# Graph attention layer and two adjacency-weighted graph layers with layer norms

A Trainium2 kernel in raw Bass, and a series of changes to it. Each change is traced through the code, then its result is given.

The kernel works through units of 256 node rows in a software pipeline: iteration `i` runs the attention stage A on unit `i`, stage E on unit `i - 1` and stage F on unit `i - 2`. The first and last iterations are unrolled and the middle ones run in a `Fori` loop, with one instruction stream each for the sync, tensor, scalar, GpSimd and vector queues. Operands are split into a high and a low half so that three partial products replace one product, and eight PSUM banks are shared by the fills of all stages. Every cross-queue order is a semaphore count: `COUNTS` gives the increments per unit, `due` turns them into thresholds, and `wait_bank` makes a fill wait for the last reader of its bank. Buffers such as `x_ln`, `x_res` and `u_s` exist once per stage and are refilled for the next unit only behind such waits.

## The inputs

The reference program's inputs, by name, type and shape:

~~~text
x: float32 [128, 64, 384]
adj: float32 [128, 64, 64]
L0_gnn_Wq: float32 [384, 384]
L0_gnn_bq: float32 [384]
L0_gnn_Wk: float32 [384, 384]
L0_gnn_bk: float32 [384]
L0_gnn_Wv: float32 [384, 384]
L0_gnn_bv: float32 [384]
L0_gnn_beta: float32 []
L1_gnn_Wl: float32 [2, 384, 384]
L1_gnn_bl: float32 [2, 384]
L1_gnn_Ws: float32 [2, 384, 384]
L1_gnn_bs: float32 [2, 384]
L1_gnn_Wr: float32 [2, 384, 384]
L1_gnn_br: float32 [2, 384]
L1_gnn_ln_w: float32 [2, 384]
L1_gnn_ln_b: float32 [2, 384]
~~~

## The kernel

This version passes the check below. Parts that the changes do not touch are left out, as marked.

~~~python
from contextlib import ExitStack
import concourse.bass as bass
from concourse import mybir
ALU = mybir.AluOpType
ACT = mybir.ActivationFunctionType
F32 = mybir.dt.float32
F32R = mybir.dt.float32r
F16 = mybir.dt.float16
AX_X = mybir.AxisListType.X
P = 128
N = 64
G = P // N
T = 2
UN = T * P
UG = T * G
D = 384
C = D // P
H = 12
HD = D // H
HC = H // C
PAIRS = H // 2
BP = PAIRS // 2
VC = HD + 1
BANK = 512
LN_EPS = (1e-5, 1e-5, 1e-12, 1e-12)
MASKED = -9000000000000000.0
WQ, WK, WV = 0, 1, 2
def wround(r, which):
    return 3 + 3 * r + which
FILLS = (
# ... lines 31 to 37 left out
PER = {}
for _g, _k in FILLS:
    PER[_g] = PER.get(_g, 0) + 1
LAG = {"QK": 0, "V": 0, "S": 0, "P": 0, "O": 0, "TA": -1,
       "TE": 1, "UE": 1, "DE": 1, "AE": 1, "CE": 1,
       "TF": 2, "UF": 2, "DF": 2, "AF": 2, "CF": 2}
def banks():
    out, n = {}, 0
    for fill in FILLS:
        if fill[0] == "AF":
            out[fill] = (n + 4) % 8
        else:
            out[fill] = n % 8
            n += 1
    return out
BANK_OF = banks()
COUNTS = {
    "x_in": 16, "xres_in": 16, "adj0_in": 32, "adjE_in": 16, "adjF_in": 16,
    "qx_moved": 16 * HC, "x1_aged": 16, "x1_moved": 16, "stored": 16,
    "q_hi": 6, "tA_hi": 2, "tA_full": 2, "tE_hi": 2, "tF_hi": 3, "tF_full": 3, "v_hi": 2,
    "u_hhE": 2, "u_hhF": 2, "expE": 1, "expF": 1, "d_hiE": 4, "d_hiF": 4,
    "a_hiE": 1, "a_hiF": 1, "exp0": 2, "p_hi": 8,
    "q_lo": 6, "tE_lo": 2, "v_lo": 2, "a_loE": 1, "a_loF": 1, "d_fullE": 4, "d_fullF": 4, "hsE": 2, "hsF": 2,
    "u_sumE": 2, "u_sumF": 2, "u_maxE": 1, "u_maxF": 1, "u_subE": 1, "u_subF": 1,
    "esumE": 1, "esumF": 1, "easumE": 1, "easumF": 1, "denE": 1, "denF": 1, "rdenE": 1, "rdenF": 1,
    "attnE": 1, "attnF": 1, "diagE": 1, "diagF": 1,
    "s_t": 1, "madd": 1, "s_sum": 4, "s_max": 2, "p_lo": 8, "osum": 2, "o_ready": 2,
    "c_readyE": 2, "c_readyF": 2, "yg": 2, "yb": 2, "zE": 2, "z0": 2, "z1": 2, "out_ready": 2,
    "stats0": 2, "stats1": 2, "statsE": 2, "statsF": 2,
    "neg_mean0": 1, "neg_mean1": 1, "neg_meanE": 1, "mv0": 2, "mv1": 2, "mvE": 2, "mvF": 2, "ve0": 1, "ve1": 1, "veE": 1, "veF": 1,
    "d_loE": 4, "d_loF": 4, "tF_lo": 3, "tA_lo": 2, "eaE": 1, "eaF": 1, "deE": 1, "deF": 1, "maskedE": 2, "maskedF": 2,
    "shift0": 1, "shift1": 1, "shiftE": 1, "rstd0": 1, "rstd1": 1, "rstdE": 1, "rstdF": 1,
    "xb": 1, "s_sub": 2, "x1": 2,
}
def build(nc, x, adj, weights, cols, rows, biases, beta, out):
    U = x.shape[0] // UG
    ctx = ExitStack()
    with ctx:
        def sb(name, shape, dt=F32):
            return ctx.enter_context(nc.sbuf_tensor(name, shape, dt))
        w_hi = sb("w_hi", [P, 9, C, D], F32R)
        w_lo = sb("w_lo", [P, 9, C, D], F32R)
        param_cols = sb("param_cols", [P, 4, C])
# ... lines 81 to 83 left out
        ident = sb("ident", [P, P])
        eye = sb("eye", [P, N])
        later = sb("later", [P, P])
        earlier = sb("earlier", [P, P])
        half_power = sb("half_power", [P, T])
        x_ln = sb("x_ln", [P, T, D])
        x_res = sb("x_res", [P, T, D])
        adj0 = sb("adj0", [P, UG, N])
# ... lines 92 to 129 left out
        def chunks_of(*bufs):
            return [b[:, k * D:(k + 1) * D] for b in bufs for k in range(b.shape[1] // D)]
# ... lines 132 to 136 left out
        bank = [ctx.enter_context(nc.psum_tensor(f"bank{b}", [P, BANK], F32)) for b in range(8)]
        sem = {n: ctx.enter_context(nc.semaphore(n)) for n in COUNTS}
        filled = {g: ctx.enter_context(nc.semaphore(f"filled_{g}")) for g in PER}
        const_in = ctx.enter_context(nc.semaphore("const_in"))
        w_in = [ctx.enter_context(nc.semaphore(f"w_in{n}")) for n in range(9)]
        bias_in = ctx.enter_context(nc.semaphore("bias_in"))
        w_hi_done = ctx.enter_context(nc.semaphore("w_hi_done"))
        w_lo_done = ctx.enter_context(nc.semaphore("w_lo_done"))
        pool_const = ctx.enter_context(nc.semaphore("pool_const"))
        zeroed = ctx.enter_context(nc.semaphore("zeroed"))
        dve_const = ctx.enter_context(nc.semaphore("dve_const"))
        def live(u):
            return not isinstance(u, int) or 0 <= u < U
        def is_first(u):
            return isinstance(u, int) and u == 0
        def due(name, u, k=None):
            return u * COUNTS[name] + (COUNTS[name] if k is None else k)
        def nth(g, u, k):
            return u * PER[g] + k + 1
        def ps(g, k):
            return bank[BANK_OF[g, k]]
        def wait_bank(pe, i, g, k):
            at = FILLS.index((g, k))
            mine = BANK_OF[g, k]
            earlier_fills = [(f, 0) for f in reversed(FILLS[:at])]
            for back in (1, 2, 3):
                earlier_fills += [(f, back) for f in reversed(FILLS)]
            for (pg, pk), back in earlier_fills:
                u = i - back - LAG[pg]
                if BANK_OF[pg, pk] == mine and live(u):
                    name, k_read = last_read(pg, pk)
                    pe.wait_ge(sem[name], due(name, u, k_read))
                    return
        def last_read(g, k):
            return {
                "QK": ("q_lo", 2 * k + 2), "V": ("v_lo", k + 1), "S": ("s_sum", k + 1),
                "P": ("p_lo", 2 * k + 2), "O": ("o_ready", k + 1), "TF": ("tF_hi", 2 + k),
                "TE": ("tE_lo", k + 1), "TA": ("tA_hi", k + 1),
                "U" + g[1:]: ("u_sum" + g[1:], 2), "A" + g[1:]: ("a_lo" + g[1:], 1),
                "D" + g[1:]: ("hs" + g[1:], k // 3 + 1) if k % 3 == 1 else ("d_full" + g[1:], 2 * (k // 3) + (k % 3) // 2 + 1),
                "C" + g[1:]: ("c_ready" + g[1:], k + 1),
            }[g]
        block = ctx.enter_context(nc.Block())
        SPECIAL_FIRST = range(-1, 3)
        LOOP = (3, U - 2)
        SPECIAL_LAST = range(U - 2, U + 3)
        def iterations(eng, body):
            for i in SPECIAL_FIRST:
                body(i)
            with eng.Fori(*LOOP) as i:
                body(i)
            for i in SPECIAL_LAST:
                body(i)
        @block.sync
        def _(sp):
            def x_rows(u):
                return x.rearrange("b n d -> (b n) d")[bass.ds(u * UN, UN), :].rearrange("(t p) d -> p t d", p=P)
            def adj_rows(u):
                return adj.rearrange("b i j -> (b i) j")[bass.ds(u * UN, UN), :].rearrange("(t p) j -> p t j", p=P)
            def load_adj0(u):
                src = adj[bass.ds(u * UG, UG), :, :].rearrange("g q k -> q g k")
                for h in range(2):
                    sp.dma_start(adj0[h * N:(h + 1) * N, :, :], src).then_inc(sem["adj0_in"], 16)
            sp.dma_start(x_ln[:, :, :], x_rows(0)).then_inc(sem["x_in"], 16)
            def load_weight(n):
                for c in range(C):
                    sp.dma_start(w_landing[n][c], weights[n, c * P:(c + 1) * P, :]).then_inc(w_in[n], 16)
            for n in range(6):
                load_weight(n)
                if n == 1:
                    sp.dma_start(param_cols[:, :, :], cols).then_inc(const_in, 16)
                    sp.dma_start(param_rows[:, :, :].rearrange("p a d -> p (a d)"),
                                 rows.partition_broadcast(P)).then_inc(const_in, 16)
                    sp.dma_start(beta_col[:, :], beta.partition_broadcast(P)).then_inc(const_in, 16)
                if n == 2:
                    sp.dma_start(x_res[:, :, :], x_rows(0)).then_inc(sem["xres_in"], 16)
                    load_adj0(0)
            sp.dma_start(bias_rows[:, :, :].rearrange("p n d -> p (n d)"), biases.rearrange("n d -> (n d)")
                         .partition_broadcast(P)).then_inc(bias_in, 16)
            def body(i):
# ... lines 217 to 245 left out
                if live(u + 1) and live(u):
                    sp.wait_ge(sem["x1_aged"], due("x1_aged", u))
                    sp.wait_ge(sem["z1"], due("z1", u))
                    sp.dma_start(x_res[:, :, :], x_rows(u + 1)).then_inc(sem["xres_in"], 16)
                if live(i - 1):
                    if live(i - 2):
                        sp.wait_ge(sem["eaF"], due("eaF", i - 2))
                    sp.dma_start(adjs["F"][:, :, :], adj_rows(i - 1)).then_inc(sem["adjF_in"], 16)
                if live(i):
                    if live(i - 1):
                        sp.wait_ge(sem["eaE"], due("eaE", i - 1))
                    sp.dma_start(adjs["E"][:, :, :], adj_rows(i)).then_inc(sem["adjE_in"], 16)
                if live(i + 1) and live(i):
                    sp.wait_ge(sem["madd"], due("madd", i))
                    load_adj0(i + 1)
                if live(i + 2):
                    sp.wait_ge(filled["TA"], nth("TA", i + 1, 1))
                    sp.dma_start(x_ln[:, :, :], x_rows(i + 2)).then_inc(sem["x_in"], 16)
            iterations(sp, body)
            sp.wait_ge(sem["stored"], due("stored", U - 1))
        @block.tensor
        def _(pe):
            def transposes(i, g, stage_, src, u):
                for b, chunks in enumerate(((0, 1), (2,))):
                    wait_bank(pe, i, g, b)
                    for c in chunks:
                        for t in range(T):
                            col = (c - chunks[0]) * UN + t * P
                            last = nc.tensor.transpose(ps(g, b)[:, col:col + P], src[:, t, c * P:(c + 1) * P], ident[:, :])
                    last.then_inc(filled[g], 1)
            def project(out_ap, w, m, h_, node0, nodes, finish=None):
                n = 0
                for c in range(C):
                    for wh, hh in ((w_lo, 0), (w_hi, 1), (w_hi, 0)):
                        last = nc.tensor.matmul(out_ap, wh[:, w, c, m * P:(m + 1) * P], h_[:, c, hh, node0:node0 + nodes],
                                                start=(n == 0), stop=(n == 3 * C - 1))
                        n += 1
                return last
            def dense(out_ap, w, h_, t):
                n = 0
                for c in range(C):
                    for hh, wh in ((1, w_hi), (0, w_lo), (0, w_hi)):
                        last = nc.tensor.matmul(out_ap, h_[:, c, hh, t * P:(t + 1) * P], wh[:, w, c, :],
                                                start=(n == 0), stop=(n == 3 * C - 1))
                        n += 1
                return last
            def similarity(i, g, stage_):
                wait_bank(pe, i, g, 0)
                h_ = hT[stage_]
                for t in range(T):
                    tile = slice(t * P, (t + 1) * P)
                    both = ps(g, 0)[:, t * 2 * P:(t + 1) * 2 * P]
                    cross = ps(g, 0)[:, t * 2 * P + P:(t + 1) * 2 * P]
                    for c in range(C):
                        nc.tensor.matmul(both, h_[:, c, 0, tile], h_[:, c, :, tile], start=(c == 0), stop=False)
                        last = nc.tensor.matmul(cross, h_[:, c, 1, tile], h_[:, c, 0, tile], start=False, stop=(c == C - 1))
                last.then_inc(filled[g], 1)
            def weigh(i, g, stage_, r, t):
                for which in range(3):
                    wait_bank(pe, i, g, 3 * t + which)
                    dense(ps(g, 3 * t + which)[:, 0:D], wround(r, which), hT[stage_], t)\
                        .then_inc(filled[g], 1)
            def flip_attention(i, g, stage_, u):
                wait_bank(pe, i, g, 0)
                pe.wait_ge(sem["attn" + stage_], due("attn" + stage_, u))
                for t in range(T):
                    last = nc.tensor.transpose(ps(g, 0)[:, t * P:(t + 1) * P],
                                               attn[stage_][:, t, :, :].rearrange("p g j -> p (g j)"), ident[:, :])
                last.then_inc(filled[g], 1)
# ... lines 315 to 345 left out
            def flip_probabilities(i, u):
                for t in range(T):
                    pe.wait_ge(sem["exp0"], due("exp0", u, t + 1))
                    for b in range(2):
                        wait_bank(pe, i, "P", 2 * t + b)
                        for pp in range(BP):
                            last = nc.tensor.transpose(ps("P", 2 * t + b)[:, pp * P:(pp + 1) * P],
                                                       s[:, t, BP * b + pp, :], ident[:, :])
                        last.then_inc(filled["P"], 1)
            def attend(i, u):
                pe.wait_ge(sem["v_lo"], due("v_lo", u))
                for t in range(T):
                    wait_bank(pe, i, "O", t)
                    pe.wait_ge(sem["p_lo"], due("p_lo", u, 4 * (t + 1)))
                    for h in range(H):
                        for n, (ph, vh) in enumerate(((1, 0), (0, 1), (0, 0))):
                            last = nc.tensor.matmul(ps("O", t)[:, h * VC:(h + 1) * VC],
                                                    px[ph][:, t, h, :, :].rearrange("p g q -> p (g q)"),
                                                    v_half[vh][:, t, h, :], start=(n == 0), stop=(n == 2))
                    last.then_inc(filled["O"], 1)
            def body(i):
                u0, uE, uF = i, i - 1, i - 2
                if live(u0):
                    if is_first(u0):
                        pe.wait_ge(w_lo_done, 3 * C)
                    pe.wait_ge(sem["tA_lo"], due("tA_lo", u0))
                    for b in range(3):
                        wait_bank(pe, i, "QK", b)
# ... lines 374 to 391 left out
                if live(uF):
                    pe.wait_ge(sem["tF_lo"], due("tF_lo", uF))
                    pe.wait_ge(sem["tF_hi"], due("tF_hi", uF))
                    similarity(i, "UF", "F")
# ... lines 396 to 423 left out
        def _(act):
            def split_weights(which):
                for n in which:
                    act.wait_ge(w_in[n], 16 * C)
                    for c in range(C):
                        nc.scalar.copy(w_hi[:, n, c, :], w_landing[n][c]).then_inc(w_hi_done, 1)
            split_weights(range(2))
            def norm_apply(which, u, dst, src, name):
                act.wait_ge(sem["shift" + which], due("shift" + which, u))
                act.wait_ge(sem["rstd" + which], due("rstd" + which, u))
                for t in range(T):
                    nc.scalar.activation(dst[:, t, :], src[:, t, :], ACT.Identity, bias=shift[which][:, t:t + 1],
                                         scale=rstd[which][:, t:t + 1]).then_inc(sem[name], 1)
            def relu_hi(g, stage_, u, hi_name):
                for b, chunks in enumerate(((0, 1), (2,))):
                    act.wait_ge(filled[g], nth(g, u, b))
                    nc.scalar.activation(hT[stage_][:, chunks[0]:chunks[-1] + 1, 0, :],
                                         ps(g, b)[:, 0:len(chunks) * UN].rearrange("p (c n) -> p c n", n=UN),
                                         ACT.Relu).then_inc(sem[hi_name], 1)
            def weigh_hi(stage_, u, t):
                if stage_ == "E" and live(u - 1):
                    act.wait_ge(filled["CF"], nth("CF", u - 1, t))
                for side in range(2):
                    act.wait_ge(sem["d_full" + stage_], due("d_full" + stage_, u, 2 * t + side + 1))
                    nc.scalar.copy(d_half[:, t, side, 0, :], d_full[:, side, :])\
                        .then_inc(sem["d_hi" + stage_], 1)
            def similarity_hi(g, stage_, u):
                act.wait_ge(filled[g], nth(g, u, 0))
                v = ps(g, 0)[:, :].rearrange("p (t x j) -> p t x j", t=T, x=2)
                for gr in range(G):
                    own = slice(gr * N, (gr + 1) * N)
                    nc.scalar.copy(u_s[stage_][own, :, :], v[own, :, 0, own]).then_inc(sem["u_hh" + stage_], 1)
            def similarity_exp(stage_, u):
                act.wait_ge(sem["u_sub" + stage_], due("u_sub" + stage_, u))
                nc.scalar.activation(u_s[stage_][:, :, :], u_s[stage_][:, :, :], ACT.Exp, scale=float(D) ** -0.5)\
                    .then_inc(sem["exp" + stage_], 1)
            def flip_hi(g, stage_, u):
                act.wait_ge(filled[g], nth(g, u, 0))
                nc.scalar.copy(a_half[:, 0, :, :], ps(g, 0)[:, 0:T * P].rearrange("p (t i) -> p t i", t=T))\
                    .then_inc(sem["a_hi" + stage_], 1)
            def query_key_hi(u, b):
                act.wait_ge(filled["QK"], nth("QK", u, b))
                for part in range(2):
                    m = 2 * b + part
                    dst = (q_half, k_half)[m // C][0]
                    nc.scalar.activation(dst[:, m % C, :], ps("QK", b)[:, part * UN:(part + 1) * UN], ACT.Identity,
                                         bias=param_cols[:, m // C, m % C:m % C + 1]).then_inc(sem["q_hi"], 1)
            def body(i):
# ... lines 472 to 484 left out
                if live(uF):
                    if live(u0 - 1):
                        act.wait_ge(sem["x1"], due("x1", u0 - 1))
                    if live(u0):
                        act.wait_ge(sem["tA_lo"], due("tA_lo", u0))
                    for c in range(C):
                        if c != 1:
# ... lines 492 to 535 left out
                if live(i + 1):
                    for b, chunks in enumerate(((0, 1), (2,))):
                        act.wait_ge(filled["TA"], nth("TA", i + 1, b))
                        src = ps("TA", b)[:, 0:len(chunks) * UN].rearrange("p (c n) -> p c n", n=UN)
                        span = slice(chunks[0], chunks[-1] + 1)
                        nc.scalar.activation(hT_full[:, span, :], src, ACT.Relu).then_inc(sem["tA_full"], 1)
                        nc.scalar.activation(hT["A"][:, span, 0, :], src, ACT.Relu).then_inc(sem["tA_hi"], 1)
                if is_first(i + 1):
                    split_weights(range(3, 6))
# ... lines 545 to 549 left out
            def exp_scores(u, t):
                act.wait_ge(sem["s_sub"], due("s_sub", u, t + 1))
                nc.scalar.activation(s[:, t, :, :], s[:, t, :, :], ACT.Exp).then_inc(sem["exp0"], 1)
            iterations(act, body)
        @block.gpsimd
        def _(pool):
            nc.gpsimd.memset(ident[:, :], 0.0)
            nc.gpsimd.memset(later[:, :], 0.0)
            nc.gpsimd.memset(half_power[:, :], -0.5)
            nc.gpsimd.memset(earlier[:, :], 0.0).then_inc(pool_const, 1)
            pool.wait_ge(pool_const, 1)
            for g in range(G):
                own = slice(g * N, (g + 1) * N)
                nc.gpsimd.memset(later[own, own], 1.0)
                last = nc.gpsimd.memset(earlier[own, own], 1.0)
            last.then_inc(pool_const, 1)
            pool.wait_ge(pool_const, 2)
            nc.gpsimd.affine_select(out=ident[:, :], in_=ident[:, :], compare_op=ALU.not_equal, fill=1.0,
                                    base=0, pattern=[[-1, P]], channel_multiplier=1)
            nc.gpsimd.affine_select(out=later[:, :], in_=later[:, :], compare_op=ALU.is_gt, fill=0.0,
                                    base=0, pattern=[[-1, P]], channel_multiplier=1)
            nc.gpsimd.affine_select(out=earlier[:, :], in_=earlier[:, :], compare_op=ALU.is_gt, fill=0.0,
                                    base=0, pattern=[[1, P]], channel_multiplier=-1).then_inc(pool_const, 2)
            def zero_fill():
                pool.wait_ge(w_lo_done, 3 * C)
                for half in range(2):
                    nc.gpsimd.memset(qx[half].rearrange("p a b c -> p (a b c)").bitcast(F32), 0.0)
                for half in range(2):
                    last = nc.gpsimd.memset(px[half][:, :, :, :, :].rearrange("p t h g q -> p (t h g q)").bitcast(F32), 0.0)
                last.then_inc(zeroed, 1)
            def inverse_root(which, u):
                pool.wait_ge(sem["ve" + which], due("ve" + which, u))
                nc.gpsimd.tensor_tensor(rstd[which][:, :], ve[which][:, :], half_power[:, :], ALU.pow)\
                    .then_inc(sem["rstd" + which], 1)
                if which != "F":
                    pool.wait_ge(sem["neg_mean" + which], due("neg_mean" + which, u))
                    pool.wait_ge(sem["rstd" + which], due("rstd" + which, u))
                    nc.gpsimd.tensor_tensor(shift[which][:, :], neg_mean[which][:, :], rstd[which][:, :], ALU.mult)\
                        .then_inc(sem["shift" + which], 1)
            def weigh_adjacency(stage_, u):
                pool.wait_ge(sem["adj" + stage_ + "_in"], due("adj" + stage_ + "_in", u))
                pool.wait_ge(sem["exp" + stage_], due("exp" + stage_, u))
                nc.gpsimd.tensor_tensor(ea[stage_][:, :, :], u_s[stage_][:, :, :], adjs[stage_][:, :, :], ALU.mult)\
                    .then_inc(sem["ea" + stage_], 1)
            def diagonal(stage_, u):
                pool.wait_ge(sem["attn" + stage_], due("attn" + stage_, u))
                nc.gpsimd.tensor_tensor(u_s[stage_][:, :, :], attn[stage_][:, :, 0, :],
                                        eye[:, :].unsqueeze(1).to_broadcast([P, T, N]), ALU.mult)\
                    .then_inc(sem["de" + stage_], 1)
            def weigh_lo(stage_, u, t):
                for side in range(2):
                    pool.wait_ge(sem["d_hi" + stage_], due("d_hi" + stage_, u, 2 * t + side + 1))
                    nc.gpsimd.tensor_tensor(d_half[:, t, side, 1, :], d_full[:, side, :], d_half[:, t, side, 0, :].bitcast(F32), ALU.subtract)\
                        .then_inc(sem["d_lo" + stage_], 1)
            def subtract_max(u, t):
                pool.wait_ge(sem["s_max"], due("s_max", u, t + 1))
                rows_of = s[:, t, :, :].rearrange("p a (g k) -> p (a g) k", k=N)
                nc.gpsimd.tensor_tensor(rows_of, rows_of, s_max[:, t, :].unsqueeze(2).to_broadcast([P, PAIRS * G, N]),
                                        ALU.subtract).then_inc(sem["s_sub"], 1)
            def mask(stage_, u):
                pool.wait_ge(sem["a_lo" + stage_], due("a_lo" + stage_, u))
                pool.wait_ge(sem["a_hi" + stage_], due("a_hi" + stage_, u))
                src = a_half[:, :, :, :].rearrange("p x t i -> p (x t) i").bitcast(F32)
                for side, m in enumerate((later, earlier)):
                    nc.gpsimd.tensor_tensor(a_masked[:, side, :, :, :].rearrange("p x t i -> p (x t) i"), src,
                                            m[:, :].unsqueeze(1).to_broadcast([P, 2 * T, P]), ALU.mult)\
                        .then_inc(sem["masked" + stage_], 1)
            def body(i):
                u0, uE, uF = i, i - 1, i - 2
                if live(uF):
                    for c in range(C):
                        pool.wait_ge(sem["tF_hi"], due("tF_hi", uF, c + 1))
                        pool.wait_ge(sem["tF_full"], due("tF_full", uF, c + 1))
                        nc.gpsimd.tensor_tensor(hT["F"][:, c, 1, :], hT_full[:, c, :],
                                                hT["F"][:, c, 0, :].bitcast(F32), ALU.subtract).then_inc(sem["tF_lo"], 1)
                if live(uE):
                    weigh_adjacency("E", uE)
                if live(uF):
                    weigh_adjacency("F", uF)
                if live(u0):
                    subtract_max(u0, 0)
                if live(u0):
                    subtract_max(u0, 1)
                if live(i + 1):
                    inverse_root("0", i + 1)
                if live(uF):
                    weigh_lo("F", uF, 0)
                    mask("F", uF)
                    weigh_lo("F", uF, 1)
                if live(u0):
                    pool.wait_ge(sem["xres_in"], due("xres_in", u0))
                    nc.gpsimd.tensor_tensor(x_res[:, :, :], x_res[:, :, :],
                                            param_rows[:, 0:1, :].to_broadcast([P, T, D]), ALU.add)\
                        .then_inc(sem["xb"], 1)
                if live(uF):
                    diagonal("F", uF)
                if live(uE):
                    diagonal("E", uE)
                if live(i + 1):
                    for b, span in enumerate((slice(0, 2), slice(2, 3))):
                        pool.wait_ge(sem["tA_hi"], due("tA_hi", i + 1, b + 1))
                        pool.wait_ge(sem["tA_full"], due("tA_full", i + 1, b + 1))
                        nc.gpsimd.tensor_tensor(hT["A"][:, span, 1, :], hT_full[:, span, :],
                                                hT["A"][:, span, 0, :].bitcast(F32), ALU.subtract)\
                            .then_inc(sem["tA_lo"], 1)
                if is_first(i + 1):
                    zero_fill()
                    pool.wait_ge(const_in, 48)
                if live(uE):
                    weigh_lo("E", uE, 0)
                    mask("E", uE)
                    weigh_lo("E", uE, 1)
                if live(u0):
                    pool.wait_ge(sem["xb"], due("xb", u0))
                    for t in range(T):
                        pool.wait_ge(sem["o_ready"], due("o_ready", u0, t + 1))
                        nc.gpsimd.tensor_tensor(x_res[:, t, :], o[:, t, :], x_res[:, t, :], ALU.add)\
                            .then_inc(sem["x1"], 1)
                    inverse_root("1", u0)
                if live(uE):
                    inverse_root("E", uE)
                if live(uF):
                    inverse_root("F", uF)
            iterations(pool, body)
        @block.vector
        def _(dve):
            def split_weights(which):
                for n in which:
                    for c in range(C):
                        dve.wait_ge(w_hi_done, C * n + c + 1)
                        nc.vector.tensor_tensor(w_lo[:, n, c, :], w_landing[n][c], w_hi[:, n, c, :].bitcast(F32),
                                                ALU.subtract).then_inc(w_lo_done, 1)
            for half in range(2):
                nc.vector.memset(v_half[half][:, :, :, HD:VC], 1.0 - half)
            dve.wait_ge(pool_const, 4)
            nc.vector.tensor_tensor(eye[:, :], ident[:, 0:N], ident[:, N:P], ALU.add).then_inc(dve_const, 1)
            def norm_stats(which, u, srcs, names):
                eps = LN_EPS["01EF".index(which)]
                for t in range(T):
                    if names:
                        dve.wait_ge(sem[names], due(names, u, None if COUNTS[names] != T else t + 1))
                    nc.vector.bn_stats(stats[which][:, t, :], srcs[:, t, :]).then_inc(sem["stats" + which], 1)
                dve.wait_ge(sem["stats" + which], due("stats" + which, u))
                nc.vector.memset(ve[which][:, :], eps)
                for t in range(T):
                    nc.vector.bn_aggr(mv[which][:, t, :], stats[which][:, t, :]).then_inc(sem["mv" + which], 1)
                dve.wait_ge(sem["mv" + which], due("mv" + which, u))
                nc.vector.tensor_tensor(ve[which][:, :], ve[which][:, :], mv[which][:, :, 1], ALU.add)\
                    .then_inc(sem["ve" + which], 1)
                if which != "F":
                    nc.vector.tensor_scalar(neg_mean[which][:, :], mv[which][:, :, 0], -1.0, None, ALU.mult)\
                        .then_inc(sem["neg_mean" + which], 1)
            def relu_lo(g, stage_, u, hi_name, lo_name):
                for b, chunks in enumerate(((0, 1), (2,))):
                    dve.wait_ge(sem[hi_name], due(hi_name, u, b + 1))
                    span = slice(chunks[0], chunks[-1] + 1)
                    nc.vector.scalar_tensor_tensor(hT[stage_][:, span, 1, :],
                                                   ps(g, b)[:, 0:len(chunks) * UN].rearrange("p (c n) -> p c n", n=UN), 0.0,
                                                   hT[stage_][:, span, 0, :].bitcast(F32), ALU.max, ALU.subtract)\
                        .then_inc(sem[lo_name], 1)
            def similarity_softmax_1(g, stage_, u):
                dve.wait_ge(sem["u_hh" + stage_], due("u_hh" + stage_, u))
                v = ps(g, 0)[:, :].rearrange("p (t x j) -> p t x j", t=T, x=2)
                for gr in range(G):
                    own = slice(gr * N, (gr + 1) * N)
                    nc.vector.tensor_tensor(u_s[stage_][own, :, :], v[own, :, 1, own], u_s[stage_][own, :, :], ALU.add)\
                        .then_inc(sem["u_sum" + stage_], 1)
                dve.wait_ge(sem["u_sum" + stage_], due("u_sum" + stage_, u))
                nc.vector.tensor_reduce(u_max[stage_][:, :], u_s[stage_][:, :, :], AX_X, ALU.max)\
                    .then_inc(sem["u_max" + stage_], 1)
                dve.wait_ge(sem["u_max" + stage_], due("u_max" + stage_, u))
                nc.vector.tensor_tensor(u_s[stage_][:, :, :], u_s[stage_][:, :, :],
                                        u_max[stage_][:, :].unsqueeze(2).to_broadcast([P, T, N]), ALU.subtract)\
                    .then_inc(sem["u_sub" + stage_], 1)
            def similarity_softmax_2(stage_, u):
                dve.wait_ge(sem["exp" + stage_], due("exp" + stage_, u))
                nc.vector.tensor_reduce(esum[stage_][:, :], u_s[stage_][:, :, :], AX_X, ALU.add)\
                    .then_inc(sem["esum" + stage_], 1)
                dve.wait_ge(sem["ea" + stage_], due("ea" + stage_, u))
                nc.vector.tensor_reduce(easum[stage_][:, :], ea[stage_][:, :, :], AX_X, ALU.add)\
                    .then_inc(sem["easum" + stage_], 1)
                dve.wait_ge(sem["esum" + stage_], due("esum" + stage_, u))
                dve.wait_ge(sem["easum" + stage_], due("easum" + stage_, u))
                nc.vector.scalar_tensor_tensor(den[stage_][:, :], esum[stage_][:, :], 1e-10, easum[stage_][:, :],
                                               ALU.mult, ALU.add).then_inc(sem["den" + stage_], 1)
                dve.wait_ge(sem["den" + stage_], due("den" + stage_, u))
                nc.vector.reciprocal(rden[stage_][:, :], den[stage_][:, :]).then_inc(sem["rden" + stage_], 1)
                dve.wait_ge(sem["rden" + stage_], due("rden" + stage_, u))
                nc.vector.tensor_tensor(attn[stage_][:, :, :, :],
                                        ea[stage_][:, :, :].unsqueeze(2).to_broadcast([P, T, G, N]),
                                        rden[stage_][:, :].unsqueeze(2).unsqueeze(3).to_broadcast([P, T, G, N]), ALU.mult)\
                    .then_inc(sem["attn" + stage_], 1)
            def diagonal_sum(stage_, u):
                dve.wait_ge(sem["de" + stage_], due("de" + stage_, u))
                nc.vector.tensor_reduce(diag[stage_][:, :], u_s[stage_][:, :, :], AX_X, ALU.add)\
                    .then_inc(sem["diag" + stage_], 1)
            def weigh_full(g, stage_, r, u, t):
                for which in range(3):
                    dve.wait_ge(filled[g], nth(g, u, 3 * t + which))
                    if which == 1:
                        if stage_ == "F" and live(u - 1):
                            dve.wait_ge(sem["stored"], due("stored", u - 1))
                        dst, name = c_s[stage_][:, t, :], "hs"
                    else:
                        if t == 1:
                            dve.wait_ge(sem["d_lo" + stage_], due("d_lo" + stage_, u, which // 2 + 1))
                        elif stage_ == "E" and live(u - 1):
                            dve.wait_ge(sem["d_loF"], due("d_loF", u - 1, 3 + which // 2))
                        elif stage_ == "F":
                            dve.wait_ge(sem["d_loE"], due("d_loE", u, 3 + which // 2))
                        dst, name = d_full[:, which // 2, :], "d_full"
                    nc.vector.tensor_tensor(dst, ps(g, 3 * t + which)[:, 0:D], bias_rows[:, 3 * r + which, :], ALU.add)\
                        .then_inc(sem[name + stage_], 1)
            def flip_lo(g, stage_, u):
                dve.wait_ge(sem["a_hi" + stage_], due("a_hi" + stage_, u))
                nc.vector.tensor_tensor(a_half[:, 1, :, :], ps(g, 0)[:, 0:T * P].rearrange("p (t i) -> p t i", t=T),
                                        a_half[:, 0, :, :].bitcast(F32), ALU.subtract).then_inc(sem["a_lo" + stage_], 1)
            def add_same(g, stage_, u):
                dve.wait_ge(sem["diag" + stage_], due("diag" + stage_, u))
                dve.wait_ge(sem["hs" + stage_], due("hs" + stage_, u))
                for t in range(T):
                    dve.wait_ge(filled[g], nth(g, u, t))
                    nc.vector.scalar_tensor_tensor(c_s[stage_][:, t, :], c_s[stage_][:, t, :], diag[stage_][:, t:t + 1],
                                                   ps(g, t)[:, 0:D], ALU.mult, ALU.add)\
                        .then_inc(sem["c_ready" + stage_], 1)
            def score_sums(u, t):
                for b in range(2):
                    dve.wait_ge(filled["S"], nth("S", u, 2 * t + b))
                    nc.vector.scalar_tensor_tensor(
                        s[:, t, BP * b:BP * (b + 1), :],
                        ps("S", 2 * t + b)[:, 0:BP * P].rearrange("p (a k) -> p a k", a=BP), float(HD) ** -0.5,
                        madd[:, G * t:G * (t + 1), :].rearrange("p g k -> p (g k)").unsqueeze(1)
                        .to_broadcast([P, BP, P]), ALU.mult, ALU.add).then_inc(sem["s_sum"], 1)
                dve.wait_ge(sem["s_sum"], due("s_sum", u, 2 * (t + 1)))
                nc.vector.tensor_reduce(s_max[:, t, :], s[:, t, :, :].rearrange("p a (g k) -> p (a g) k", k=N),
                                        AX_X, ALU.max).then_inc(sem["s_max"], 1)
            def query_key_lo(u, b):
                dve.wait_ge(sem["q_hi"], due("q_hi", u, 2 * b + 2))
                for part in range(2):
                    m = 2 * b + part
                    half = (q_half, k_half)[m // C]
                    nc.vector.scalar_tensor_tensor(half[1][:, m % C, :], ps("QK", b)[:, part * UN:(part + 1) * UN],
                                                   param_cols[:, m // C, m % C:m % C + 1], half[0][:, m % C, :],
                                                   ALU.add, ALU.subtract).then_inc(sem["q_lo"], 1)
            def body(i):
# ... lines 795 to 819 left out
                if live(u0):
# ... lines 821 to 828 left out
                    nc.vector.scalar_tensor_tensor(madd[:, :, :], adj0[:, :, :], beta_col[:, 0:1], madd[:, :, :],
                                                   ALU.mult, ALU.add).then_inc(sem["madd"], 1)
                if live(uE):
                    similarity_softmax_1("UE", "E", uE)
# ... lines 833 to 841 left out
                if live(i + 1):
                    norm_stats("0", i + 1, x_ln, "x_in")
                    if is_first(i + 1):
                        split_weights(range(6))
                        dve.wait_ge(const_in, 48)
                if is_first(u0):
                    split_weights(range(6, 9))
                if is_first(uE):
                    dve.wait_ge(bias_in, 16)
                if live(uF):
                    weigh_full("DF", "F", 1, uF, 0)
                    flip_lo("AF", "F", uF)
                if live(uE):
                    similarity_softmax_2("E", uE)
                if live(uF):
                    weigh_full("DF", "F", 1, uF, 1)
                if live(u0):
                    for n in range(2 * T):
                        t, b = n // 2, n % 2
                        dve.wait_ge(sem["p_hi"], due("p_hi", u0, 2 * n + 2))
                        for g in range(G):
                            own = slice(g * N, (g + 1) * N)
                            at = (own, t, slice(2 * BP * b, 2 * BP * (b + 1)), g)
                            nc.vector.tensor_tensor(px[1][at], ps("P", n)[own, 0:BP * P].rearrange("p (h q) -> p h q", q=N),
                                                    px[0][at], ALU.subtract).then_inc(sem["p_lo"], 1)
                if live(uE):
                    diagonal_sum("E", uE)
                    weigh_full("DE", "E", 0, uE, 0)
                if live(uF):
                    diagonal_sum("F", uF)
                    add_same("CF", "F", uF)
                if live(uE):
                    flip_lo("AE", "E", uE)
                if live(uF):
                    norm_stats("F", uF, c_s["F"], "c_readyF")
                if live(uE):
                    weigh_full("DE", "E", 0, uE, 1)
                if live(u0):
                    if live(uF):
                        dve.wait_ge(sem["tF_lo"], due("tF_lo", uF))
                    if live(i + 1):
                        dve.wait_ge(sem["tA_lo"], due("tA_lo", i + 1))
                    for t in range(T):
                        dve.wait_ge(filled["O"], nth("O", u0, t))
# ... lines 886 to 888 left out
                        nc.vector.tensor_tensor(o[:, t, :].rearrange("p (h d) -> p h d", h=H), v[:, :, 0:HD],
                                                o_rsum[:, t, :].unsqueeze(2).to_broadcast([P, H, HD]), ALU.mult)\
                            .then_inc(sem["o_ready"], 1)
                if live(uE):
                    add_same("CE", "E", uE)
                if live(u0):
                    norm_stats("1", u0, x_res, "x1")
                if live(uE):
                    norm_stats("E", uE, c_s["E"], "c_readyE")
            iterations(dve, body)
def kernel(x, adj, L0_gnn_Wq, L0_gnn_bq, L0_gnn_Wk, L0_gnn_bk, L0_gnn_Wv, L0_gnn_bv, L0_gnn_beta, L1_gnn_Wl, L1_gnn_bl,
# ... lines 900 to 916 left out
    args = [nc.dram_tensor(n, a.shape, mybir.dt.from_np(a.dtype), kind="ExternalInput").ap() for n, a in arrays.items()]
    out = nc.dram_tensor("out", arrays["x"].shape, F32, kind="ExternalOutput").ap()
# ... lines 919 to 921 left out
~~~

## The check

Each version is built for the chip and then run in the instruction-level simulator with its race detector on. The run must end, and the outputs must be finite and agree with the reference within bounds. A version can fail by a data race (a PSUM bank conflict among them), a semaphore race, a deadlock, NaN or inf, wrong values, a read of memory that it has not written, or a refusal by the build. The simulator fills memory that was never written with NaN and refuses most reads of bytes that still belong to an earlier tile.

## Change 1, to the kernel above

~~~diff
--- before.py
+++ after.py
@@ -60,12 +60,12 @@
     "q_lo": 6, "tE_lo": 2, "v_lo": 2, "a_loE": 1, "a_loF": 1, "d_fullE": 4, "d_fullF": 4, "hsE": 2, "hsF": 2,
     "u_sumE": 2, "u_sumF": 2, "u_maxE": 1, "u_maxF": 1, "u_subE": 1, "u_subF": 1,
     "esumE": 1, "esumF": 1, "easumE": 1, "easumF": 1, "denE": 1, "denF": 1, "rdenE": 1, "rdenF": 1,
-    "attnE": 1, "attnF": 1, "diagE": 1, "diagF": 1,
+    "attnE": 1, "attnF": 1, "deE": 1, "deF": 1, "diagE": 1, "diagF": 1,
     "s_t": 1, "madd": 1, "s_sum": 4, "s_max": 2, "p_lo": 8, "osum": 2, "o_ready": 2,
     "c_readyE": 2, "c_readyF": 2, "yg": 2, "yb": 2, "zE": 2, "z0": 2, "z1": 2, "out_ready": 2,
     "stats0": 2, "stats1": 2, "statsE": 2, "statsF": 2,
     "neg_mean0": 1, "neg_mean1": 1, "neg_meanE": 1, "mv0": 2, "mv1": 2, "mvE": 2, "mvF": 2, "ve0": 1, "ve1": 1, "veE": 1, "veF": 1,
-    "d_loE": 4, "d_loF": 4, "tF_lo": 3, "tA_lo": 2, "eaE": 1, "eaF": 1, "deE": 1, "deF": 1, "maskedE": 2, "maskedF": 2,
+    "d_loE": 4, "d_loF": 4, "tF_lo": 3, "tA_lo": 2, "eaE": 1, "eaF": 1, "maskedE": 2, "maskedF": 2,
     "shift0": 1, "shift1": 1, "shiftE": 1, "rstd0": 1, "rstd1": 1, "rstdE": 1, "rstdF": 1,
     "xb": 1, "s_sub": 2, "x1": 2,
 }
@@ -591,11 +591,6 @@
                 pool.wait_ge(sem["exp" + stage_], due("exp" + stage_, u))
                 nc.gpsimd.tensor_tensor(ea[stage_][:, :, :], u_s[stage_][:, :, :], adjs[stage_][:, :, :], ALU.mult)\
                     .then_inc(sem["ea" + stage_], 1)
-            def diagonal(stage_, u):
-                pool.wait_ge(sem["attn" + stage_], due("attn" + stage_, u))
-                nc.gpsimd.tensor_tensor(u_s[stage_][:, :, :], attn[stage_][:, :, 0, :],
-                                        eye[:, :].unsqueeze(1).to_broadcast([P, T, N]), ALU.mult)\
-                    .then_inc(sem["de" + stage_], 1)
             def weigh_lo(stage_, u, t):
                 for side in range(2):
                     pool.wait_ge(sem["d_hi" + stage_], due("d_hi" + stage_, u, 2 * t + side + 1))
@@ -641,10 +636,6 @@
                     nc.gpsimd.tensor_tensor(x_res[:, :, :], x_res[:, :, :],
                                             param_rows[:, 0:1, :].to_broadcast([P, T, D]), ALU.add)\
                         .then_inc(sem["xb"], 1)
-                if live(uF):
-                    diagonal("F", uF)
-                if live(uE):
-                    diagonal("E", uE)
                 if live(i + 1):
                     for b, span in enumerate((slice(0, 2), slice(2, 3))):
                         pool.wait_ge(sem["tA_hi"], due("tA_hi", i + 1, b + 1))
@@ -683,6 +674,7 @@
                 nc.vector.memset(v_half[half][:, :, :, HD:VC], 1.0 - half)
             dve.wait_ge(pool_const, 4)
             nc.vector.tensor_tensor(eye[:, :], ident[:, 0:N], ident[:, N:P], ALU.add).then_inc(dve_const, 1)
+            dve.wait_ge(dve_const, 1)
             def norm_stats(which, u, srcs, names):
                 eps = LN_EPS["01EF".index(which)]
                 for t in range(T):
@@ -739,7 +731,11 @@
                                         ea[stage_][:, :, :].unsqueeze(2).to_broadcast([P, T, G, N]),
                                         rden[stage_][:, :].unsqueeze(2).unsqueeze(3).to_broadcast([P, T, G, N]), ALU.mult)\
                     .then_inc(sem["attn" + stage_], 1)
-            def diagonal_sum(stage_, u):
+            def diagonal(stage_, u):
+                dve.wait_ge(sem["attn" + stage_], due("attn" + stage_, u))
+                nc.vector.tensor_tensor(u_s[stage_][:, :, :], attn[stage_][:, :, 0, :],
+                                        eye[:, :].unsqueeze(1).to_broadcast([P, T, N]), ALU.mult)\
+                    .then_inc(sem["de" + stage_], 1)
                 dve.wait_ge(sem["de" + stage_], due("de" + stage_, u))
                 nc.vector.tensor_reduce(diag[stage_][:, :], u_s[stage_][:, :, :], AX_X, ALU.add)\
                     .then_inc(sem["diag" + stage_], 1)
@@ -855,6 +851,9 @@
                     similarity_softmax_2("E", uE)
                 if live(uF):
                     weigh_full("DF", "F", 1, uF, 1)
+                    diagonal("F", uF)
+                if live(uE):
+                    diagonal("E", uE)
                 if live(u0):
                     for n in range(2 * T):
                         t, b = n // 2, n % 2
@@ -865,10 +864,8 @@
                             nc.vector.tensor_tensor(px[1][at], ps("P", n)[own, 0:BP * P].rearrange("p (h q) -> p h q", q=N),
                                                     px[0][at], ALU.subtract).then_inc(sem["p_lo"], 1)
                 if live(uE):
-                    diagonal_sum("E", uE)
                     weigh_full("DE", "E", 0, uE, 0)
                 if live(uF):
-                    diagonal_sum("F", uF)
                     add_same("CF", "F", uF)
                 if live(uE):
                     flip_lo("AE", "E", uE)
~~~

The change moves the `diagonal` product from the GpSimd queue to the vector queue, joins it with the reduction into `diag`, issues both earlier in the body, and adds a wait on `dve_const`. Two things are to be checked: whether `weigh_adjacency` has finished reading `u_s` before `diagonal` overwrites it, and whether the next unit's `similarity_hi` writes `u_s` only after the reduction into `diag` has read it.

`weigh_adjacency` on GpSimd reads `u_s` and increments `ea` once per unit. `attn` is incremented only in `similarity_softmax_2`, which has by then waited for `ea` and for `esum`, its own read of `u_s`, both at u + 1. `diagonal` waits for `attn` at u + 1, so both readers are done. Its reduction waits for `de`, and `eye` has the `dve_const` wait; the Trainium skill's page "VectorE: DVE Perf Modes" says issue order alone does not cover such reads.

For F, vector body u + 2 waits for `diagF` in `add_same("CF", "F", uF)` before `norm_stats` raises `veE` for unit u + 1. GpSimd waits for that `veE`, then issues `tF_lo` of u + 1 in its next body. PE waits for it before `similarity(i, "UF", "F")`, whose fill `similarity_hi` awaits.

For E, `LAG` 1 puts fills TE and UE of u + 1 in iteration u + 2. UE reads the low half that `relu_lo` writes on the vector queue, behind iteration u + 1's `diagE` wait. The reduction precedes both overwrites.

Verdict: it passes the check.

Result: the version passed the check.

## Change 2, on top of change 1

~~~diff
--- before.py
+++ after.py
@@ -173,7 +173,8 @@
                 "P": ("p_lo", 2 * k + 2), "O": ("o_ready", k + 1), "TF": ("tF_hi", 2 + k),
                 "TE": ("tE_lo", k + 1), "TA": ("tA_hi", k + 1),
                 "U" + g[1:]: ("u_sum" + g[1:], 2), "A" + g[1:]: ("a_lo" + g[1:], 1),
-                "D" + g[1:]: ("hs" + g[1:], k // 3 + 1) if k % 3 == 1 else ("d_full" + g[1:], 2 * (k // 3) + (k % 3) // 2 + 1),
+                "D" + g[1:]: (("hs" + g[1:], k // 3 + 1) if k % 3 == 1
+                              else ("d_full" + g[1:], 2 * (k // 3) + (k % 3) // 2 + 1)),
                 "C" + g[1:]: ("c_ready" + g[1:], k + 1),
             }[g]
         block = ctx.enter_context(nc.Block())
@@ -197,7 +198,6 @@
                 src = adj[bass.ds(u * UG, UG), :, :].rearrange("g q k -> q g k")
                 for h in range(2):
                     sp.dma_start(adj0[h * N:(h + 1) * N, :, :], src).then_inc(sem["adj0_in"], 16)
-            sp.dma_start(x_ln[:, :, :], x_rows(0)).then_inc(sem["x_in"], 16)
             def load_weight(n):
                 for c in range(C):
                     sp.dma_start(w_landing[n][c], weights[n, c * P:(c + 1) * P, :]).then_inc(w_in[n], 16)
~~~

The change wraps the "D" entry of `last_read` in parentheses over two lines and removes the `x_ln` load of `x_rows(0)` that preceded `load_weight` on the sync queue. Two things are to be checked: whether the "D" entry still yields the same semaphore and count for every `k`, and whether `x_in` reaches `due("x_in", 0)` with unit 0's rows in `x_ln`.

The value of the "D" entry was already one conditional expression, and the parentheses enclose exactly that. For k = 0 to 5 it gives `d_full` 1, `hs` 1, `d_full` 2, `d_full` 3, `hs` 2, `d_full` 4, within the 4 and 2 of `COUNTS`. The entry is unchanged.

`COUNTS` gives `x_in` 16 increments per unit, one transfer. The load in the sync body takes `x_rows(i + 2)`, and `i` starts at -1, so it covers units 1 and up. The removed line was unit 0's share. `due("x_in", 0)` is 16, and the count is 0.

In iteration -1 the vector queue parks in `norm_stats("0", i + 1, x_ln, "x_in")`, so `ve0` stays 0. GpSimd parks in `inverse_root("0", i + 1)`, needing `ve0` at 1, so `shift0` stays 0. `norm_apply` needs `shift0` at 1, so `z0` stays at 0 of 2, and the TA transposes of those normalised rows cannot start. `filled["TA"]` stays 0, while the load of `x_rows(1)`, the next source of `x_in`, requires `nth("TA", 0, 1)` = 2. The circle is closed.

Verdict: it deadlocks.

Result: the version deadlocked.

~~~text
DeadlockException: Deadlock detected!
simulate(): machine quiescent with 30 timeline(s) still parked — deadlock:
  core 0 I-318: parked on DeviceAcquire { device: Engine { engine: PE, component: WAIT_STAGE }, role: OTHER, parts: DeviceParts { mask: 65535, mode: 0 } }
  core 0 I-318: parked on SemWait { wait: SyncWait { sync_type: semaphore, id: 167, ant_name: Some("z0"), wait_mode: sem_ge_imm, wait_value: Some(2), wait_reg: None }, receive_overhead_ns: 29 }
  core 0 I-319: parked on DeviceAcquire { device: Engine { engine: PE, component: WAIT_STAGE }, role: OTHER, parts: DeviceParts { mask: 65535, mode: 0 } }
  core 0 I-320: parked on DeviceAcquire { device: Engine { engine: PE, component: WAIT_STAGE }, role: OTHER, parts: DeviceParts { mask: 65535, mode: 0 } }
[cut]
~~~

## Change 3, to the kernel above

~~~diff
--- before.py
+++ after.py
@@ -173,7 +173,8 @@
                 "P": ("p_lo", 2 * k + 2), "O": ("o_ready", k + 1), "TF": ("tF_hi", 2 + k),
                 "TE": ("tE_lo", k + 1), "TA": ("tA_hi", k + 1),
                 "U" + g[1:]: ("u_sum" + g[1:], 2), "A" + g[1:]: ("a_lo" + g[1:], 1),
-                "D" + g[1:]: ("hs" + g[1:], k // 3 + 1) if k % 3 == 1 else ("d_full" + g[1:], 2 * (k // 3) + (k % 3) // 2 + 1),
+                "D" + g[1:]: (("hs" + g[1:], k // 3 + 1) if k % 3 == 1
+                              else ("d_full" + g[1:], 2 * (k // 3) + (k % 3) // 2 + 1)),
                 "C" + g[1:]: ("c_ready" + g[1:], k + 1),
             }[g]
         block = ctx.enter_context(nc.Block())
@@ -197,7 +198,6 @@
                 src = adj[bass.ds(u * UG, UG), :, :].rearrange("g q k -> q g k")
                 for h in range(2):
                     sp.dma_start(adj0[h * N:(h + 1) * N, :, :], src).then_inc(sem["adj0_in"], 16)
-            sp.dma_start(x_ln[:, :, :], x_rows(0)).then_inc(sem["x_in"], 16)
             def load_weight(n):
                 for c in range(C):
                     sp.dma_start(w_landing[n][c], weights[n, c * P:(c + 1) * P, :]).then_inc(w_in[n], 16)
~~~

The change removes the `x_ln` transfer issued ahead of the weight loads on the sync queue and splits the "D" entry of `last_read` across two parenthesised lines. Two things are to be checked: whether unit 0's rows reach `x_ln` before `norm_stats("0", 0, ...)` reads them, and whether the sync queue's first wait on `filled["TA"]` can be satisfied by work that does not depend on later loads.

`norm_stats("0", i + 1, x_ln, "x_in")` first runs at `i` = -1, for unit 0, and waits for `x_in` at 0 * 16 + 16 = 16. `COUNTS` allots one 16-increment transfer per unit. The load kept in the sync body reads `x_rows(i + 2)`, which at `i` = -1 is already unit 1. With the early line gone, no transfer carries unit 0's rows into `x_ln`, and `x_in` stands at 0 of 16.

That body load is behind `sp.wait_ge(filled["TA"], nth("TA", i + 1, 1))`, which is 2 at `i` = -1. TA holds the transposes of unit 0's normalised rows. They need `z0` at 2, which comes from `norm_apply`; `norm_apply` needs `shift0` at 1 from GpSimd; GpSimd's `inverse_root` needs `ve0` at 1; and `ve0` is raised after the `bn_stats` that is parked on `x_in`.

So unit 1's load waits on TA, and TA waits through `z0`, `shift0` and `ve0` on `x_in`, which only that load could next raise. Every count in the ring is 0. The parenthesised "D" entry is the same expression and plays no part.

Verdict: it deadlocks.

Result: the version deadlocked.

~~~text
DeadlockException: Deadlock detected!
simulate(): machine quiescent with 30 timeline(s) still parked — deadlock:
  core 0 I-318: parked on DeviceAcquire { device: Engine { engine: PE, component: WAIT_STAGE }, role: OTHER, parts: DeviceParts { mask: 65535, mode: 0 } }
  core 0 I-318: parked on SemWait { wait: SyncWait { sync_type: semaphore, id: 165, ant_name: Some("z0"), wait_mode: sem_ge_imm, wait_value: Some(2), wait_reg: None }, receive_overhead_ns: 29 }
  core 0 I-319: parked on DeviceAcquire { device: Engine { engine: PE, component: WAIT_STAGE }, role: OTHER, parts: DeviceParts { mask: 65535, mode: 0 } }
  core 0 I-320: parked on DeviceAcquire { device: Engine { engine: PE, component: WAIT_STAGE }, role: OTHER, parts: DeviceParts { mask: 65535, mode: 0 } }
[cut]
~~~
